# A change to a kernel

A Trainium2 kernel in raw Bass. Each change is traced through the code before it is run; then its result is given, and at the end why.

## The inputs

From the reference program:

~~~python
kernel_name = 'mk_recurrent_d1_jaxref_r8_0b3c7f'
~~~

The reference program's inputs, by name, type and shape:

~~~text
L0_attn_hidden_states: float32 [2, 1024, 512]
L0_attn_Wq: float32 [4096, 512]
L0_attn_Wk: float32 [1024, 512]
L0_attn_Wv: float32 [1024, 512]
L0_attn_Wo: float32 [512, 4096]
L0_attn_Wg: float32 [4096, 512]
L0_attn_Win: float32 [32, 512]
L0_attn_dt_bias: float32 [32]
L0_attn_A_log_bias: float32 [32]
L0_attn_gnorm_w: float32 [128]
L0_ffn_gate: float32 [8, 16]
L0_ffn_kernel: float32 [512, 512]
L0_ffn_bias: float32 [512]
L0_ffn_lora_A: float32 [16, 32, 512]
L0_ffn_lora_B: float32 [16, 512, 32]
L0_ffn_lora_A_shared: float32 [32, 512]
L0_ffn_lora_B_shared: float32 [512, 32]
~~~

## The kernel

This version passes the check below. Parts that the changes do not touch are left out, as marked.

~~~python
from contextlib import ExitStack
import numpy as np
import concourse.bass as bass
from concourse import mybir
from concourse.alu_op_type import AluOpType as ALU
ACT = mybir.ActivationFunctionType
F32 = mybir.dt.float32
F32R = mybir.dt.float32r
P = 128
BATCH, SEQ, HID = 2, 1024, 512
HEADS, GROUPS, D = 32, 8, 128
R = HEADS // GROUPS
KT = HID // P
C = 128
CH = SEQ // C
UNIT = 512
CU = UNIT // C
STEPS = GROUPS * CH
NLORA, RANK = 16, 32
LB = 4
NT = NLORA * RANK // P
KERN = 4
QGKV, WO = 10, 4
SLABS = QGKV + WO
STREAM = KERN + GROUPS * SLABS
RING = 4
SLOT = [m % RING for m in range(SLABS)]
PER_GROUP = [SLOT.count(r) for r in range(RING)]
USES = [1 + len(range(r, QGKV, RING)) + PER_GROUP[r] * (GROUPS - 1) + 1 for r in range(RING)]
BACK = [2, 2, 6, 6] + [RING] * (SLABS - RING)
LN_EPS = 1e-5
RMS_EPS = 1e-5
G_MIN = -43.0
FILL = -1e30
def after(k):
    return k + 2
def build(nc, x, wstream, kern, win, lora_a, lora_b, shared_a, shared_b, gate, dt_bias, a_log, gnorm,
          bias, cos_t, sin_t, cos_n, sin_n, consts, out):
    ctx = ExitStack()
    with ctx:
        def sb(name, cols, dt=F32, rows=P):
            return ctx.enter_context(nc.sbuf_tensor(name, [rows, cols], dt))
        def sem(name):
            return ctx.enter_context(nc.semaphore(name))
        gl_dram = nc.dram_tensor("gate_layer", (BATCH * SEQ, HID), F32, kind="Internal").ap()
        cum_dram = nc.dram_tensor("decay_rows", (BATCH * 2 * P, C), F32, kind="Internal").ap()
# ... lines 47 to 60 left out
        scal_all = sb("scal_all", 4 * CH * HEADS)
        ahead = sb("ahead", 2 * CH * R)
        scal = sb("scal", 2 * CH * R)
        gnc = sb("gnc", 1)
# ... lines 65 to 94 left out
        pS, pY, pZ, pC, pO, pQ, pG, pK = [
            ctx.enter_context(nc.psum_tensor(n, [P, 512], F32))
# ... lines 97 to 102 left out
        def slab(w, k):
            return w[:, k * 512:(k + 1) * 512]
        def chunk_of(v, s):
            return v[:, s // CU, :, (s % CU) * C:(s % CU + 1) * C]
        def heads(t):
            return t.rearrange("p (h t) -> p h t", h=R)
        ahead_v = ahead[:, :].rearrange("p (k c h) -> p k c h", k=2, c=CH)
        scal_v = scal[:, :].rearrange("p (k c h) -> p k c h", k=2, c=CH)
        NEG, W = range(2)
        DT, CD = range(2)
# ... lines 113 to 132 left out
        SA, SB, SX, SW = 4, 6, 10, 12
# ... lines 134 to 146 left out
        act_names = ("vs_hi", "s_hi", "w_hi", "expg", "decay", "q_hi", "ysq", "ysq_hi", "v32", "v_hi", "kn_hi",
                     "ln_ss", "rms", "kt_hi", "y_hi", "exp_gate", "ln_gate", "sigm")
        (a_vsh, a_sh, a_wh, a_eg, a_dec, a_qh, a_y2, a_y2h, a_v, a_vh, a_knh, a_ln, a_r, a_kth, a_yh,
         a_e, a_u, a_sg) = act_sems = [sem("act_" + n) for n in act_names]
        dve_names = ("scal", "negg", "s_decayed", "vs_lo", "s_lo", "rope", "w_lo", "acc", "krope", "k32",
                     "v_lo", "kn_lo", "state", "kt_lo", "ysq_lo", "ygated", "gclamp")
        (v_scal, v_neg, v_sf, v_vsl, v_sl, v_rope, v_wl, v_acc, v_kr, v_k, v_vl, v_knl, v_st,
         v_ktl, v_y2l, v_yg, v_gc) = dve_sems = [sem("dve_" + n) for n in dve_names]
        pool_names = ("mask", "qsum", "q_lo", "q_decayed", "gated_rms", "y_lo", "silu")
        (g_mask, g_q, g_ql, g_qe, g_t, g_yl, g_silu) = pool_sems = [sem("pool_" + n) for n in pool_names]
        ln_stat, ln_mv, ln_lnv, ln_rstd, ln_xn, ln_tr, ln_xh, ln_xl = [
# ... lines 158 to 166 left out
        def replaced(s, last):
            if s < 2:
                return [(QGKV + h, h) for h in (2 * s, 2 * s + 1)]
            if s < CH - 1 and not last:
                return [(2 * (s - 2) + i, WO + 2 * (s - 2) + i) for i in range(2)]
            return []
        def prologue_order():
            return list(enumerate([8, 9, 0, 1, 2, 3, 4, 5, 6, 7]))
# ... lines 175 to 180 left out
        def a_cat(w):
            return w[:, SA * 512:(SA + 2) * 512].rearrange("p (m r) -> p m r", r=2 * RANK)
# ... lines 183 to 185 left out
        def x_hi(f, act, b, i):
            act.wait_ge(ln_tr, after(b * CH + i))
            f(xh_v[:, :, i * C:(i + 1) * C], [pS, pY][i % 2][:, :].rearrange("p (k t) -> p k t", k=KT), ACT.Copy
              ).then_inc(ln_xh, 1)
        def credit(eng, sems):
            for s_ in sems:
                eng.sem_inc(s_, 1)
        @block.sync
        def _(sp):
# ... lines 195 to 198 left out
            def decay_rows(c, T, row):
                if c > 0:
                    sp.wait_ge(a_eg, after(T + c - 2))
                    sp.wait_ge(g_mask, after(T + c - 2))
                sp.dma_start(gb[:, (c % 2) * 512:(c % 2 + 1) * 512],
                             cum_rows[bass.ds(row, 1), :].to_broadcast([P, R * C])).then_inc(gb_in[c % 2], 16)
            def slab_load(n, slot, back, src):
                if back:
                    sp.wait_ge(v_wl, after(n - back))
                sp.dma_start(raw[:, slot * 512:(slot + 1) * 512], src).then_inc(raw_in[slot], 16)
            def steps(b, g, last):
                T = b * STEPS + g * CH
                N = b * STREAM + KERN + g * SLABS + QGKV
                row = b * (CH * GROUPS) + g
                for s in range(CH):
                    ms = [m for _, m in (replaced(0, last) if s == 0 else []) + replaced(s + 1, last)]
                    if s > 0:
                        decay_rows(s + 1, T, row + (s + 1) * GROUPS if s < CH - 1 else row + 1
                                   ) if not (last and s == CH - 1) else None
                    for m in ms:
                        slab_load(N + m, SLOT[m], BACK[m], wstream[bass.ds((g * SLABS + QGKV + m) * P, P), :])
                    if s == 0:
                        decay_rows(1, T, row + GROUPS)
# ... lines 222 to 273 left out
        def _(pe):
            credit(pe, pe_sems + [ln_tr, ax_pe, gl_pe])
            def mm(o, l, r, start, stop):
                return nc.tensor.matmul(o, l, r, start=start, stop=stop)
            def mm3(o, lh_, ll_, rh_, rl_, start, stop):
                mm(o, lh_, rh_, start, False)
                mm(o, lh_, rl_, False, False)
                return mm(o, ll_, rh_, False, stop)
            def scores(t):
                pe.wait_ge(a_qh, after(t)); pe.wait_ge(g_ql, after(t))
                pe.wait_ge(a_kth, after(t)); pe.wait_ge(v_ktl, after(t))
                pe.wait_ge(v_sf, after(t - 1))
                mm3(pS[:, :], kth[:, :], ktl[:, :], qh[:, :], ql[:, :], True, True).then_inc(pe_s, 1)
            def project(bank, k, usb, h_sem, task):
                for kt in range(KT):
                    cols = slice(k * 512 + kt * P, k * 512 + (kt + 1) * P)
                    tok = slice(usb * UNIT, (usb + 1) * UNIT)
                    last = mm3(bank[:, :], wh[:, cols], wl[:, cols], xh_v[:, kt, tok], xl_v[:, kt, tok],
                               kt == 0, kt == KT - 1)
                last.then_inc(h_sem, 1)
            def queries(p, h, usb, n):
                if n is not None:
                    pe.wait_ge(v_wl, after(n))
                pe.wait_ge(v_rope, after(p - 1))
                project(pQ, 2 * h, usb, pe_q, p)
            def gates(p, h, usb, n):
                if n is not None:
                    pe.wait_ge(v_wl, after(n))
                pe.wait_ge(v_gc, after(p - 1))
                project(pG, 2 * h + 1, usb, pe_g, p)
            def keys_values(c, tile, n):
                if n is not None:
                    pe.wait_ge(v_wl, after(n))
                pe.wait_ge(a_kth, after(c - 1)); pe.wait_ge(v_ktl, after(c - 1))
                tok = slice(tile * C, (tile + 1) * C)
                for kt in range(KT):
                    cols = slice(8 * 512 + kt * 256, 8 * 512 + (kt + 1) * 256)
                    last = mm3(pK[:, 0:256], xh_v[:, kt, tok], xl_v[:, kt, tok], wh[:, cols], wl[:, cols],
                               kt == 0, kt == KT - 1)
                last.then_inc(pe_kv, 1)
            def key_transpose(c):
                pe.wait_ge(v_k, after(c)); pe.wait_ge(a_v, after(c))
                nc.tensor.transpose(pK[:, 256:384], k32[:, :], ident).then_inc(pe_kt, 1)
# ... lines 317 to 330 left out
            def chunk_state(t):
                pe.wait_ge(a_knh, after(t)); pe.wait_ge(v_knl, after(t))
                pe.wait_ge(a_vsh, after(t)); pe.wait_ge(v_vsl, after(t))
                pe.wait_ge(v_st, after(t - 1))
                mm3(pC[:, :], knh[:, :], knl[:, :], vsh[:, :], vsl[:, :], True, True).then_inc(pe_cs, 1)
            def sum_squares(t):
                pe.wait_ge(a_y2h, after(t)); pe.wait_ge(v_y2l, after(t))
                mm(pZ[:, :], ones_r[:, :], sh[:, :], True, False)
                mm(pZ[:, :], ones_r[:, :], sl[:, :], False, True).then_inc(pe_ss, 1)
            def output(t, n):
                pe.wait_ge(a_yh, after(t)); pe.wait_ge(g_yl, after(t))
                pe.wait_ge(v_acc, after(t - 1))
                for h in range(R):
                    if n is not None:
                        pe.wait_ge(v_wl, after(n + h))
                    cols = slice(h * C, (h + 1) * C)
                    w = slice((QGKV + h) * 512, (QGKV + h + 1) * 512)
                    last = mm3(pO[:, :], yh[:, cols], yl[:, cols], wh[:, w], wl[:, w], h == 0, h == R - 1)
                last.then_inc(pe_o, 1)
            def steps(b, g, first, last):
                T = b * STEPS + g * CH
                N = b * STREAM + KERN + g * SLABS + QGKV
                for s in range(CH):
                    t = T + s
                    ahead = not (last and s >= CU)
                    usb = 1 if s < CU else 0
                    scores(t)
                    if ahead:
                        queries(t + CU, s % CU, usb, None if s < CU else N + WO + 2 * (s - CU))
                    if not (last and s == CH - 1):
                        keys_values(t + 1, (s + 1) % CH, N + WO + 9 if s == CH - 1 else None)
                    attention(t, s)
                    if not (first and s == 0):
                        output(t - 1, N if s == 1 else None)
                    sum_squares(t)
                    chunk_state(t)
                    if not (last and s == CH - 1):
                        key_transpose(t + 1)
                    if ahead:
                        gates(t + CU, s % CU, usb, None if s < CU else N + WO + 2 * (s - CU) + 1)
                if last:
                    output(T + CH - 1, None)
# ... lines 373 to 463 left out
        def _(act):
# ... lines 465 to 468 left out
            def f(o, i, func, **kw):
                return nc.scalar.activation(o, i, func, **kw)
            def w_hi_at(n, slot, loaded, k, scale=1.0):
                act.wait_ge(raw_in[slot], loaded)
                f(slab(wh, k), raw[:, slot * 512:(slot + 1) * 512], ACT.Copy, scale=scale).then_inc(a_wh, 1)
            def w_hi_first(b, base, m, k):
                w_hi_at(base + m, m % RING, 16 * (b * USES[m % RING] + 2 + m // RING), k)
            def w_hi(b, g, N, m, k):
                slot = SLOT[m]
                nth = [j for j in range(SLABS) if SLOT[j] == slot].index(m)
                before = 1 + len(range(slot, QGKV, RING))
                w_hi_at(N + m, slot, 16 * (b * USES[slot] + before + g * PER_GROUP[slot] + nth + 1), k,
                        gnc[:, 0:1] if m < WO else 1.0)
            def state_values(t, s):
                act.wait_ge(a_v, after(t))
                act.wait_ge(pe_cs, after(t - 1))
                for h in range(R):
                    last = f(vsh[:, h * D:(h + 1) * D], v32, ACT.Copy, scale=ahead_v[:, W, s, h:h + 1])
                last.then_inc(a_vsh, 1)
            def scores_hi(t):
                act.wait_ge(v_sf, after(t))
                act.wait_ge(pe_ss, after(t - 1))
                f(sh[:, :], dec[:, :], ACT.Copy).then_inc(a_sh, 1)
            def exp_cum(c, par, T):
                act.wait_ge(gb_in[par % 2], 8 * T + 16 * (par // 2 + 1))
                act.wait_ge(g_qe, after(c - 1))
                f(eg[:, :], gb[:, (par % 2) * 512:(par % 2 + 1) * 512], ACT.Exp).then_inc(a_eg, 1)
            def decay(c, cc):
                act.wait_ge(g_mask, after(c))
                for h in range(R):
                    last = f(dec[:, h * C:(h + 1) * C], dec[:, h * C:(h + 1) * C], ACT.Exp,
                             bias=ahead_v[:, NEG, cc, h:h + 1])
                last.then_inc(a_dec, 1)
            def q_hi(c, s):
                act.wait_ge(pe_s, after(c - 1))
                f(heads(qh[:, :]), chunk_of(q_v, s), ACT.Copy).then_inc(a_qh, 1)
            def y_square(t):
                act.wait_ge(pe_y, after(t))
                act.wait_ge(a_yh, after(t - 1)); act.wait_ge(g_yl, after(t - 1))
                f(yw[:, :], pY[:, :], ACT.Square).then_inc(a_y2, 1)
                f(sh[:, :], pY[:, :], ACT.Square).then_inc(a_y2h, 1)
            def values(c):
                act.wait_ge(pe_kv, after(c))
                act.wait_ge(v_vsl, after(c - 1))
                act.wait_ge(v_vl, after(c - 1))
                f(kv32[:, :], pK[:, 0:2 * P], ACT.Copy).then_inc(a_v, 1)
            def values_hi(c):
                act.wait_ge(a_v, after(c))
                act.wait_ge(pe_y, after(c - 1))
                f(vh[:, :], v32, ACT.Copy).then_inc(a_vh, 1)
            def keys_hi(c):
                act.wait_ge(v_k, after(c))
                act.wait_ge(pe_cs, after(c - 1))
                f(knh[:, :], k32[:, :], ACT.Copy).then_inc(a_knh, 1)
            def keys_t_hi(c):
                act.wait_ge(pe_kt, after(c))
                act.wait_ge(pe_s, after(c - 1))
                f(kth[:, :], pK[:, 256:384], ACT.Copy).then_inc(a_kth, 1)
            def rms(t):
                act.wait_ge(pe_ss, after(t))
                f(yw[:, :], pZ[:, :], ACT.Ln, scale=1.0 / D, bias=eps_rms).then_inc(a_ln, 1)
                act.wait_ge(a_ln, after(t))
                f(yw[:, :], yw[:, :], ACT.Exp, scale=-0.5).then_inc(a_r, 1)
            def y_hi(t):
                act.wait_ge(v_yg, after(t))
                act.wait_ge(pe_o, after(t - 1))
                f(yh[:, :], yw[:, :], ACT.Copy).then_inc(a_yh, 1)
            def sigmoid(pre, sig, sems, k, ready, free):
                e_, u_, s_ = sems
                act.wait_ge(ready, after(k))
                if free is not None:
                    act.wait_ge(free[0], after(free[1]))
                f(sig[:, :], pre[:, :], ACT.Exp, scale=-1.0).then_inc(e_, 1)
                act.wait_ge(e_, after(k))
                f(sig[:, :], sig[:, :], ACT.Ln, bias=1.0).then_inc(u_, 1)
                act.wait_ge(u_, after(k))
                f(sig[:, :], sig[:, :], ACT.Exp, scale=-1.0).then_inc(s_, 1)
            def gate_sigmoid(p):
                sigmoid(gcb, sg, (a_e, a_u, a_sg), p, v_gc, (g_silu, p - 1))
            def steps(b, g, last):
                T = b * STEPS + g * CH
                N = b * STREAM + KERN + g * SLABS + QGKV
                for s in range(CH):
                    t = T + s
                    new = replaced(s, last)
                    nxt = not (last and s == CH - 1)
                    scores_hi(t)
                    if nxt:
                        exp_cum(t + 1, s + 1, T)
                    if s == 1:
                        for k, m in new:
                            w_hi(b, g, N, m, k)
                    if nxt:
                        if s == CH - 1:
                            act.wait_ge(v_neg, after(b * GROUPS + g + 1))
                        decay(t + 1, (s + 1) % CH)
                        if s % CU < CU - 1:
                            q_hi(t + 1, (s + 1) % CH)
                        values(t + 1)
                    y_square(t)
                    if nxt:
                        values_hi(t + 1)
                        if s % CU == CU - 1:
                            act.wait_ge(g_q, after(t + CU))
                            q_hi(t + 1, (s + 1) % CH)
                    if s >= 2 and new:
                        if s == CH - 2:
                            act.wait_ge(pe_kv, after(t + 1))
                        else:
                            act.wait_ge(pe_g, after(t + CU - 2))
                        for k, m in new:
                            w_hi(b, g, N, m, k)
                    rms(t)
                    if nxt:
                        keys_t_hi(t + 1)
                        keys_hi(t + 1)
                        state_values(t + 1, (s + 1) % CH)
                    if s == 0:
                        act.wait_ge(pe_o, after(T - 1))
                        for k, m in new:
                            w_hi(b, g, N, m, k)
                    y_hi(t)
                    if not (last and s >= CU):
                        gate_sigmoid(t + CU)
            with act.Fori(0, BATCH) as b:
                act.wait_ge(cst_in, 6 * 16)
                act.wait_ge(p0_const, 1)
                for i in range(CH):
                    n = b * CH + i
                    act.wait_ge(ln_mv, after(n))
                    f(rstd[:, i % 2:i % 2 + 1], mv[:, i % 2, 1:2], ACT.Ln, bias=eps_ln).then_inc(ln_lnv, 1)
                    act.wait_ge(ln_lnv, after(n))
                    f(rstd[:, i % 2:i % 2 + 1], rstd[:, i % 2:i % 2 + 1], ACT.Exp, scale=-0.5).then_inc(ln_rstd, 1)
                    if i >= 1:
                        x_hi(f, act, b, i - 1)
                x_hi(f, act, b, CH - 1)
                act.wait_ge(lora_in, (b + 1) * 160)
                f(wh[:, SW * 512:SW * 512 + KT * HEADS], win32, ACT.Copy).then_inc(p0["win_hi"], 1)
                act.wait_ge(p0["logits"], b + 1)
                f(dtT[:, 0:512], pC[0:HEADS, :], ACT.Copy)
                f(dtT[:, 512:1024], pO[0:HEADS, :], ACT.Copy).then_inc(p0["logits_sb"], 1)
                act.wait_ge(p0["a_eff"], b + 1)
                f(a_cat(wh)[:, :, 0:RANK], pQ[:, :].rearrange("p (m r) -> p m r", r=RANK), ACT.Copy)
                for kt in range(KT):
                    f(a_cat(wh)[:, kt * LB:(kt + 1) * LB, RANK:2 * RANK],
                      ash[:, kt, :].unsqueeze(1).to_broadcast([P, LB, RANK]), ACT.Copy)
                act.wait_ge(p0["b_eff"], b + 1)
                for q in range(LB):
                    f(wh[0:RANK, (SB + q) * 512:(SB + q + 1) * 512], pG[q * RANK:(q + 1) * RANK, :], ACT.Copy)
                for q in range(LB):
                    last = f(wh[RANK:2 * RANK, (SB + q) * 512:(SB + q + 1) * 512], bsh, ACT.Copy)
                last.then_inc(p0["ab_hi"], 1)
                for k in range(KERN):
                    w_hi_at(b * STREAM + k, k, USES[k] * 16 * b + 16, k)
                for q in range(LB):
                    act.wait_ge(ax_pe, after(b * LB + q))
                    f(wh[0:64, SX * 512 + q * 256:SX * 512 + (q + 1) * 256], [pC, pZ][q % 2][0:64, 0:256],
                      ACT.Copy).then_inc(ax_hi, 1)
                act.wait_ge(p0["z"], b + 1)
                f(tr[:, 0:256], tq[:, 0:256], ACT.Abs).then_inc(p0["abs"], 1)
                act.wait_ge(p0["abs"], b + 1)
                f(eg[:, 0:256], tr[:, 0:256], ACT.Exp, scale=-1.0).then_inc(p0["u"], 1)
                f(expA, expA, ACT.Exp).then_inc(p0["exp_a"], 1)
                act.wait_ge(p0["w"], b + 1)
                f(tr[:, 256:512], eg[:, 256:512], ACT.Ln).then_inc(p0["ln_w"], 1)
                def tile_sigmoid(i):
                    n = b * CH + i
                    sigmoid(gl_pre[i % 2], gl_sig[i % 2], (gl_e, gl_u, gl_s), n, gl_c,
                            (gl_g, n - 2) if i >= 2 else None)
                tile_sigmoid(0)
                tile_sigmoid(1)
                act.wait_ge(p0["cum"], b + 1)
                f(k_cum, pS[:, 0:256], ACT.Copy).then_inc(p0["cum_sb"], 1)
                tile_sigmoid(2)
                tile_sigmoid(3)
                act.wait_ge(p0["last"], b + 1)
                f(eg[:, 0:256], pO[:, 0:256], ACT.Copy).then_inc(p0["rows_sb"], 1)
                f(cd_all, pY[:, 0:256], ACT.Exp).then_inc(p0["chunk_decay"], 1)
                act.wait_ge(p0["rest"], b + 1)
                f(rest, rest, ACT.Exp).then_inc(p0["exp_rest"], 1)
                for i in range(4, CH):
                    tile_sigmoid(i)
                base, P0 = b * STREAM + KERN, b * STEPS
                act.wait_ge(gl_pe, after(b * CH + CH - 1))
                order = prologue_order()
                for m, k in order[0:4]:
                    w_hi_first(b, base, m, k)
                values(P0)
                values_hi(P0)
                keys_hi(P0)
                for m, k in order[4:6]:
                    w_hi_first(b, base, m, k)
                act.wait_ge(cum_out, (b + 1) * 32)
                exp_cum(P0, 0, P0)
                gate_sigmoid(P0)
                keys_t_hi(P0)
                act.wait_ge(v_neg, after(b * GROUPS))
                state_values(P0, 0)
                for m, k in order[6:8]:
                    w_hi_first(b, base, m, k)
                gate_sigmoid(P0 + 1)
                for m, k in order[8:10]:
                    w_hi_first(b, base, m, k)
                gate_sigmoid(P0 + 2)
                act.wait_ge(g_q, after(P0 + CU - 1))
                q_hi(P0, 0)
                decay(P0, 0)
                gate_sigmoid(P0 + 3)
                steps(b, 0, False)
                with act.Fori(1, GROUPS - 1) as g:
                    steps(b, g, False)
                steps(b, GROUPS - 1, True)
        @block.vector
        def _(dve):
            credit(dve, dve_sems + [ln_stat, ln_mv, ln_xn, ln_xl, ax_lo, gl_z, gl_c, fin_m])
            tt = nc.vector.tensor_tensor
            stt = nc.vector.scalar_tensor_tensor
            def minus(o, whole, hi):
                return tt(o, whole, hi.bitcast(F32), ALU.subtract)
            def w_lo(n, slot, k, scale=None):
                dve.wait_ge(a_wh, after(n))
                src = raw[:, slot * 512:(slot + 1) * 512]
                if scale is None:
                    minus(slab(wl, k), src, slab(wh, k)).then_inc(v_wl, 1)
                else:
                    stt(out=slab(wl, k), in0=src, scalar=scale, in1=slab(wh, k).bitcast(F32),
                        op0=ALU.mult, op1=ALU.subtract).then_inc(v_wl, 1)
            def decayed_scores(t, s):
                dve.wait_ge(pe_s, after(t)); dve.wait_ge(a_dec, after(t))
                for h in range(R):
                    c = slice(h * C, (h + 1) * C)
                    last = stt(out=dec[:, c], in0=pS[:, c], scalar=scal_v[:, DT, s, h:h + 1], in1=dec[:, c],
                               op0=ALU.mult, op1=ALU.mult)
                last.then_inc(v_sf, 1)
            def state_values_lo(t, s):
                dve.wait_ge(a_vsh, after(t))
                for h in range(R):
                    c = slice(h * D, (h + 1) * D)
                    last = stt(out=vsl[:, c], in0=v32, scalar=ahead_v[:, W, s, h:h + 1],
                               in1=vsh[:, c].bitcast(F32), op0=ALU.mult, op1=ALU.subtract)
                last.then_inc(v_vsl, 1)
            def scores_lo(t):
                dve.wait_ge(a_sh, after(t)); dve.wait_ge(v_sf, after(t))
                minus(sl[:, :], dec[:, :], sh[:, :]).then_inc(v_sl, 1)
            def rope(p, usb):
                dve.wait_ge(pe_q, after(p))
                dve.wait_ge(g_q, after(p - 1))
                tok = slice(usb * UNIT, (usb + 1) * UNIT)
                tt(tq[:, :], pQ[:, :], cosT[:, tok], ALU.mult)
                tt(tr[0:64, :], pQ[64:128, :], sinT[64:128, tok], ALU.mult)
                tt(tr[64:128, :], pQ[0:64, :], sinT[0:64, tok], ALU.mult).then_inc(v_rope, 1)
            def accumulate(t, c, first):
                dve.wait_ge(pe_o, after(t)); dve.wait_ge(v_acc, after(t - 1))
                a = acc[:, c * 512:(c + 1) * 512]
                if first:
                    nc.vector.tensor_copy(a, pO[:, :]).then_inc(v_acc, 1)
                else:
                    tt(a, pO[:, :], a, ALU.add).then_inc(v_acc, 1)
            def key_rope(c, cc):
                dve.wait_ge(a_v, after(c))
                cs = cosN[:, cc * 64:(cc + 1) * 64].unsqueeze(1).to_broadcast([P, 2, 64])
                tt(ka[:, :].rearrange("p (a d) -> p a d", a=2), kv32[:, 0:P].rearrange("p (a d) -> p a d", a=2),
                   cs, ALU.mult)
                tt(kb[:, 0:64], kv32[:, 64:128], sinN[:, cc * P:cc * P + 64], ALU.mult)
                tt(kb[:, 64:128], kv32[:, 0:64], sinN[:, cc * P + 64:(cc + 1) * P], ALU.mult).then_inc(v_kr, 1)
                dve.wait_ge(v_kr, after(c))
                dve.wait_ge(pe_kt, after(c - 1)); dve.wait_ge(a_knh, after(c - 1))
                tt(k32[:, :], ka[:, :], kb[:, :], ALU.add).then_inc(v_k, 1)
            def values_lo(c):
                dve.wait_ge(a_v, after(c)); dve.wait_ge(a_vh, after(c))
                minus(vl[:, :], v32, vh[:, :]).then_inc(v_vl, 1)
            def keys_lo(c):
                dve.wait_ge(a_knh, after(c))
                minus(knl[:, :], k32[:, :], knh[:, :]).then_inc(v_knl, 1)
            def keys_t_lo(c):
                dve.wait_ge(a_kth, after(c))
                minus(ktl[:, :], pK[:, 256:384], kth[:, :]).then_inc(v_ktl, 1)
            def state(t, s):
                dve.wait_ge(pe_cs, after(t)); dve.wait_ge(v_st, after(t - 1))
                if s == 0:
                    nc.vector.tensor_copy(st32[:, :], pC[:, :]).then_inc(v_st, 1)
                    return
                for h in range(R):
                    c = slice(h * D, (h + 1) * D)
                    last = stt(out=st32[:, c], in0=st32[:, c], scalar=scal_v[:, CD, s, h:h + 1], in1=pC[:, c],
                               op0=ALU.mult, op1=ALU.add)
                last.then_inc(v_st, 1)
            def gated(t):
                dve.wait_ge(g_t, after(t))
                tt(yw[:, :], pY[:, :], yw[:, :], ALU.mult).then_inc(v_yg, 1)
            def gate_clamp(p):
                dve.wait_ge(pe_g, after(p))
                dve.wait_ge(g_silu, after(p - 1))
                nc.vector.tensor_scalar(gcb[:, :], pG[:, :], G_MIN, None, ALU.max).then_inc(v_gc, 1)
            def scalars(dst, first, b, g, done):
                nc.vector.tensor_copy(
                    dst[:, :].rearrange("p (m h) -> p m h", h=R),
                    scal_all[:, first * 256:(first + 2) * 256].rearrange("p (m h) -> p m h", h=HEADS)
                    [:, :, bass.ds(g * R, R)]).then_inc(done, 1)
                dve.wait_ge(done, after(b * GROUPS + g))
            def steps(b, g, first, last):
                T = b * STEPS + g * CH
                N = b * STREAM + KERN + g * SLABS + QGKV
                for s in range(CH):
                    t = T + s
                    if s == 0:
                        dve.wait_ge(v_st, after(t - 1))
                        scalars(scal, 2, b, g, v_scal)
                    new = replaced(s, last)
                    nxt = not (last and s == CH - 1)
                    decayed_scores(t, s)
                    scores_lo(t)
                    if s == CH - 1 and not last:
                        dve.wait_ge(a_dec, after(t)); dve.wait_ge(a_vsh, after(t))
                        scalars(ahead, 0, b, g + 1, v_neg)
                    if s == 1:
                        for k, m in new:
                            w_lo(N + m, SLOT[m], k, gnc[:, 0:1])
                    if not (last and s >= CU):
                        rope(t + CU, 1 if s < CU else 0)
                    if nxt:
                        key_rope(t + 1, (s + 1) % CH)
                    dve.wait_ge(a_y2, after(t)); dve.wait_ge(a_y2h, after(t))
                    minus(sl[:, :], yw[:, :], sh[:, :]).then_inc(v_y2l, 1)
                    if nxt:
                        values_lo(t + 1)
                    if s >= 2:
                        for k, m in new:
                            w_lo(N + m, SLOT[m], k)
                    if not (first and s == 0):
                        accumulate(t - 1, (s - 1) % CH, first)
                    state(t, s)
                    if nxt:
                        keys_t_lo(t + 1)
                        keys_lo(t + 1)
                        state_values_lo(t + 1, (s + 1) % CH)
                    if s == 0:
                        for k, m in new:
                            w_lo(N + m, SLOT[m], k, gnc[:, 0:1])
                    gated(t)
                    if not (last and s >= CU):
                        gate_clamp(t + CU)
                if last:
                    accumulate(T + CH - 1, CH - 1, False)
            nc.vector.memset(eps_ln, LN_EPS)
            nc.vector.memset(eps_rms, RMS_EPS).then_inc(p0_const, 1)
            with dve.Fori(0, BATCH) as b:
                dve.wait_ge(cst_in, 6 * 16)
                def statistics(i):
                    n = b * CH + i
                    dve.wait_ge(x_in[i % 2], b * (CH // 2 * 16) + 16 * (i // 2 + 1))
                    dve.wait_ge(ln_mv, after(n - 1))
                    nc.vector.bn_stats(stats[:, i % 2, :], xt[i % 2]).then_inc(ln_stat, 1)
                    dve.wait_ge(ln_stat, after(n))
                    dve.wait_ge(ln_rstd, after(n - 1))
                    dve.sem_inc(passed, 1)
                    nc.vector.bn_aggr(mv[:, i % 2, :], stats[:, i % 2, :]).then_inc(ln_mv, 1)
                def x_lo(i):
                    dve.wait_ge(ln_xh, after(b * CH + i))
                    o = xl_v[:, :, i * C:(i + 1) * C]
                    minus(o, [pS, pY][i % 2][:, :].rearrange("p (k t) -> p k t", k=KT),
                          xh_v[:, :, i * C:(i + 1) * C]).then_inc(ln_xl, 1)
                statistics(0)
                for i in range(CH):
                    n = b * CH + i
                    if i < CH - 1:
                        statistics(i + 1)
                    dve.wait_ge(ln_rstd, after(n))
                    dve.wait_ge(ln_mv, after(n))
                    if i >= 2:
                        dve.wait_ge(ln_tr, after(n - 2))
                    nc.vector.tensor_scalar(xn[i % 2], xt[i % 2], mv[:, i % 2, 0:1], rstd[:, i % 2:i % 2 + 1],
                                            ALU.subtract, ALU.mult).then_inc(ln_xn, 1)
                    if i >= 1:
                        x_lo(i - 1)
                x_lo(CH - 1)
                dve.wait_ge(lora_in, (b + 1) * 160)
                dve.wait_ge(p0["win_hi"], b + 1)
                minus(wl[:, SW * 512:SW * 512 + KT * HEADS], win32, wh[:, SW * 512:SW * 512 + KT * HEADS]
                      ).then_inc(p0["win_lo"], 1)
                for t in range(NT):
                    last = tt(mix[:, t, :].rearrange("p (b r) -> p b r", r=RANK),
                              gateP[:, t, :].unsqueeze(2).to_broadcast([P, LB, RANK]),
# ... lines 852 to 893 left out
                stt(out=dt, in0=z, scalar=0.0, in1=d, op0=ALU.max, op1=ALU.add).then_inc(p0["dt"], 1)
                dve.wait_ge(p0["dt"], b + 1); dve.wait_ge(p0["exp_a"], b + 1)
                stt(out=gb[:, 512:768].rearrange("p (c h) -> p c h", c=CH),
                    in0=dt.rearrange("p (c h) -> p c h", c=CH), scalar=-1.0,
                    in1=expA.unsqueeze(1).to_broadcast([P, CH, HEADS]), op0=ALU.mult, op1=ALU.mult
                    ).then_inc(p0["g"], 1)
                def pre_silu(i):
                    n = b * CH + i
                    dve.wait_ge(gl_pe, after(n))
                    if i >= 2:
                        dve.wait_ge(gl_g, after(n - 2))
                    tt(gl_pre[i % 2][:, :], gl_bank[i % 2][:, :], biasB, ALU.add).then_inc(gl_z, 1)
                    dve.wait_ge(gl_z, after(n))
                    nc.vector.tensor_scalar(gl_pre[i % 2][:, :], gl_pre[i % 2][:, :], G_MIN, None, ALU.max
                                            ).then_inc(gl_c, 1)
                pre_silu(0)
                pre_silu(1)
                dve.wait_ge(p0["cum_sb"], b + 1)
                nc.vector.tensor_scalar(neg_all, k_cum, -1.0, None, ALU.mult
                                        ).then_inc(p0["neg_cum"], 1)
                pre_silu(2)
                pre_silu(3)
                dve.wait_ge(p0["last"], b + 1); dve.wait_ge(p0["chunk_decay"], b + 1)
                tt(rest, pY[:, 0:256], k_cum, ALU.subtract).then_inc(p0["rest"], 1)
                dve.wait_ge(p0["exp_rest"], b + 1)
                tt(w_all, rest, dt, ALU.mult).then_inc(p0["w_state"], 1)
                for i in range(4, CH):
                    pre_silu(i)
                base, P0 = b * STREAM + KERN, b * STEPS
                order = prologue_order()
                dve.wait_ge(p0["neg_cum"], b + 1); dve.wait_ge(p0["w_state"], b + 1)
                dve.wait_ge(p0["chunk_decay"], b + 1)
                dve.wait_ge(a_dec, after(P0 - 1)); dve.wait_ge(a_vsh, after(P0 - 1))
                scalars(ahead, 0, b, 0, v_neg)
                nc.vector.memset(acc[:, (CH - 1) * 512:CH * 512], 0.0)
                for m_, k in order[0:4]:
                    w_lo(base + m_, m_ % RING, k)
                key_rope(P0, 0)
                values_lo(P0)
                keys_lo(P0)
                for m_, k in order[4:6]:
                    w_lo(base + m_, m_ % RING, k)
                for s_ in gl_out:
                    dve.wait_ge(s_, (b + 1) * (CH // 2 * 16))
                rope(P0, 0)
                gate_clamp(P0)
                keys_t_lo(P0)
                state_values_lo(P0, 0)
                for m_, k in order[6:8]:
                    w_lo(base + m_, m_ % RING, k)
                rope(P0 + 1, 0)
                gate_clamp(P0 + 1)
                for m_, k in order[8:10]:
                    w_lo(base + m_, m_ % RING, k)
                rope(P0 + 2, 0)
                gate_clamp(P0 + 2)
                rope(P0 + 3, 0)
                gate_clamp(P0 + 3)
                steps(b, 0, True, False)
                with dve.Fori(1, GROUPS - 1) as g:
                    steps(b, g, False, False)
                steps(b, GROUPS - 1, False, True)
                dve.wait_ge(v_acc, after(b * STEPS + STEPS - 1))
                for i in range(CH):
                    dve.wait_ge(fin_in[i], (b + 1) * 32)
                    q = q32[:, i * 512:(i + 1) * 512]
                    tt(q, acc[:, i * 512:(i + 1) * 512], q, ALU.mult).then_inc(fin_m, 1)
        @block.gpsimd
        def _(pool):
            credit(pool, pool_sems + [gl_g, fin_a])
            tt = nc.gpsimd.tensor_tensor
            def mask(c, par, T):
                pool.wait_ge(gb_in[par % 2], 8 * T + 16 * (par // 2 + 1))
                pool.wait_ge(a_sh, after(c - 1)); pool.wait_ge(v_sl, after(c - 1))
                pool.sem_inc(passed, 1)
                nc.gpsimd.affine_select(
                    out=dec[:, :], in_=gb[:, (par % 2) * 512:(par % 2 + 1) * 512], compare_op=ALU.is_ge,
                    fill=FILL, base=0, pattern=[[0, R], [1, C]], channel_multiplier=-1).then_inc(g_mask, 1)
            def q_sum(p, par, h):
                pool.wait_ge(v_rope, after(p))
                tt(q_v[:, par, h, :], tq[:, :], tr[:, :], ALU.add).then_inc(g_q, 1)
            def q_lo(c, s):
                pool.wait_ge(a_qh, after(c))
                pool.wait_ge(pe_s, after(c - 1))
                tt(heads(ql[:, :]), chunk_of(q_v, s), heads(qh[:, :]).bitcast(F32), ALU.subtract
                   ).then_inc(g_ql, 1)
            def q_decayed(c, s):
                pool.wait_ge(a_eg, after(c)); pool.wait_ge(g_ql, after(c))
                q = chunk_of(q_v, s)
                tt(q, q, heads(eg[:, :]), ALU.mult).then_inc(g_qe, 1)
            def gated_rms(t, s):
                pool.wait_ge(a_r, after(t))
                tt(heads(yw[:, :]), heads(yw[:, :]), chunk_of(s_v, s), ALU.mult).then_inc(g_t, 1)
            def y_lo(t):
                pool.wait_ge(a_yh, after(t))
                pool.wait_ge(v_yg, after(t)); pool.wait_ge(pe_o, after(t - 1))
                tt(yl[:, :], yw[:, :], yh[:, :].bitcast(F32), ALU.subtract).then_inc(g_yl, 1)
            def silu(p, par, h):
                pool.wait_ge(a_sg, after(p))
                tt(s_v[:, par, h, :], gcb[:, :], sg[:, :], ALU.mult).then_inc(g_silu, 1)
            def steps(b, g, last):
                T = b * STEPS + g * CH
                for s in range(CH):
                    t = T + s
                    ahead = not (last and s >= CU)
                    par = 1 if s < CU else 0
                    nxt = not (last and s == CH - 1)
                    if nxt:
                        mask(t + 1, s + 1, T)
                    if ahead:
                        pool.wait_ge(pe_y, after(t - 1))
                        q_sum(t + CU, par, s % CU)
                    if nxt:
                        q_lo(t + 1, (s + 1) % CH)
                        q_decayed(t + 1, (s + 1) % CH)
                    if s % CU == 0:
                        pool.wait_ge(g_silu, after(t + CU - 1))
                    gated_rms(t, s)
                    y_lo(t)
                    if ahead:
                        silu(t + CU, par, s % CU)
            with pool.Fori(0, BATCH) as b:
                for i in range(CH):
                    n = b * CH + i
                    pool.wait_ge(gl_s, after(n))
                    pool.wait_ge(gl_c, after(n))
                    if i >= 2:
                        pool.wait_ge(gl_out[i % 2], b * (CH // 2 * 16) + i // 2 * 16)
                    tt(gl_res[i % 2][:, :], gl_pre[i % 2][:, :], gl_sig[i % 2][:, :], ALU.mult).then_inc(gl_g, 1)
                P0 = b * STEPS
                pool.wait_ge(gl_s, after(b * CH + CH - 1))
                mask(P0, 0, P0)
                for h in range(R):
                    q_sum(P0 + h, 0, h)
                    if h == R - 1:
                        q_lo(P0, 0)
                        q_decayed(P0, 0)
                    silu(P0 + h, 0, h)
                steps(b, 0, False)
                with pool.Fori(1, GROUPS - 1) as g:
                    steps(b, g, False)
                steps(b, GROUPS - 1, True)
                for i in range(CH):
                    n = b * CH + i
                    pool.wait_ge(fin_m, after(n))
                    q = q32[:, i * 512:(i + 1) * 512]
                    tt(q, q, s32[:, i * 512:(i + 1) * 512], ALU.add).then_inc(fin_a, 1)
def kernel(**inputs):
    import concourse.bacc as bacc
    from concourse.bass_utils import run_bass_kernel_spmd as run
    f32 = np.float32
    a = {k.replace("L0_attn_", "").replace("L0_ffn_", "f_"): np.asarray(v) for k, v in inputs.items()}
    def by_head(w):
        return w.reshape(-1, R if w.shape[0] == HEADS * D else 1, D, KT, P).transpose(0, 1, 4, 3, 2)
    wq, wg = by_head(a["Wq"]), by_head(a["Wg"])
    wk, wv = by_head(a["Wk"])[:, 0], by_head(a["Wv"])[:, 0]
    kv = np.stack([wk, wv], axis=3).reshape(GROUPS, P, 2, 512).transpose(0, 2, 1, 3)
    qg = np.stack([wq, wg], axis=2).reshape(GROUPS, 2 * R, P, 512)
    wo = a["Wo"].T.reshape(GROUPS, R, P, HID)
    stream = np.concatenate([qg, kv, wo], axis=1).reshape(GROUPS * SLABS * P, 512)
    inv = (1.0 / np.power(f32(10000.0), np.arange(0, D, 2, dtype=f32) / f32(D))).astype(f32)
    ang = np.arange(SEQ, dtype=f32)[:, None] * inv
    cos, sin = np.cos(ang.astype(np.float64)).astype(f32), np.sin(ang.astype(np.float64)).astype(f32)
    cos_t = np.concatenate([cos, cos], axis=1).T
    sin_t = np.concatenate([sin, -sin], axis=1).T
    cos_n = cos.reshape(CH, C, 64).transpose(1, 0, 2).reshape(C, CH * 64)
    sin_n = np.concatenate([-sin, sin], axis=1).reshape(CH, C, P).transpose(1, 0, 2).reshape(C, CH * P)
    i = np.arange(P)
    consts = np.concatenate([np.eye(P), i[:, None] <= i[None, :], np.repeat((i == P - 1)[:, None], P, 1),
                             np.ones((P, P)), (i % RANK)[:, None] == np.arange(RANK)], axis=1).astype(f32)
    arrays = {
        "x": a["hidden_states"].reshape(BATCH * SEQ, HID),
        "wstream": stream,
        "kern": a["f_kernel"],
        "win": a["Win"].reshape(HEADS, KT, P).transpose(2, 1, 0).reshape(P, KT * HEADS),
        "lora_a": a["f_lora_A"].reshape(NLORA * RANK, HID),
        "lora_b": a["f_lora_B"].transpose(0, 2, 1).reshape(NLORA * RANK, HID),
        "shared_a": a["f_lora_A_shared"].reshape(RANK, KT, P).transpose(2, 1, 0).reshape(P, KT * RANK),
        "shared_b": a["f_lora_B_shared"].T,
        "gate": np.repeat(a["f_gate"].reshape(BATCH, LB, NT, P // RANK).transpose(0, 3, 2, 1), RANK, axis=1
                          ).reshape(BATCH * P, NT * LB),
        "dt_bias": a["dt_bias"].reshape(1, HEADS),
        "a_log": a["A_log_bias"].reshape(1, HEADS),
        "gnorm": a["gnorm_w"].reshape(P, 1),
        "bias": a["f_bias"].reshape(1, HID),
# ... lines 1079 to 1082 left out
    for name, v in arrays.items():
        maps[name] = np.ascontiguousarray(v)
        args.append(nc.dram_tensor(name, maps[name].shape, F32, kind="ExternalInput").ap())
    out = nc.dram_tensor("out", (BATCH * SEQ, HID), F32, kind="ExternalOutput").ap()
# ... lines 1087 to 1090 left out
~~~

## The check

Each version is built for the chip and then run in the instruction-level simulator with its race detector on. The run must end, and the outputs must be finite and agree with the reference within bounds. A version can fail by a data race, a semaphore race, a deadlock, NaN or inf, wrong values, a read of memory that it has not written, or a refusal by the build. The simulator fills memory that was never written with NaN and refuses most reads of bytes that still belong to an earlier tile. The race detector takes semaphore waits and drains, with what follows from them, as order. Queue order serves between TensorE's matmuls and transposes, except in the row-tile case below; on another engine it does not order a compute instruction's write after an earlier compute instruction's read, whatever the distance. It also counts as data races, when nothing orders them, two engines on one PSUM bank and 32-partition quadrant, reads included; two matmuls from different row tiles of one tiling mode into one bank and quadrant; and two Pool instructions in which different Q7 cores both read or both write the same 16 partitions, the cores being counted from each operand's start partition. A wait on an engine's compute instruction covers its earlier compute instructions. Most reads of SBUF or PSUM bytes last written under another tensor's name are refused, padding included.

## Change 1, to the kernel above

~~~diff
--- before.py
+++ after.py
@@ -553,11 +553,13 @@
                     new = replaced(s, last)
                     nxt = not (last and s == CH - 1)
                     scores_hi(t)
-                    if nxt:
-                        exp_cum(t + 1, s + 1, T)
                     if s == 1:
                         for k, m in new:
                             w_hi(b, g, N, m, k)
+                    if not (last and s > CU):
+                        gate_sigmoid(t + CU - 1)
+                    if nxt:
+                        exp_cum(t + 1, s + 1, T)
                     if nxt:
                         if s == CH - 1:
                             act.wait_ge(v_neg, after(b * GROUPS + g + 1))
@@ -588,8 +590,6 @@
                         for k, m in new:
                             w_hi(b, g, N, m, k)
                     y_hi(t)
-                    if not (last and s >= CU):
-                        gate_sigmoid(t + CU)
             with act.Fori(0, BATCH) as b:
                 act.wait_ge(cst_in, 6 * 16)
                 act.wait_ge(p0_const, 1)
@@ -673,7 +673,6 @@
                 act.wait_ge(g_q, after(P0 + CU - 1))
                 q_hi(P0, 0)
                 decay(P0, 0)
-                gate_sigmoid(P0 + 3)
                 steps(b, 0, False)
                 with act.Fori(1, GROUPS - 1) as g:
                     steps(b, g, False)
@@ -777,9 +776,10 @@
                     new = replaced(s, last)
                     nxt = not (last and s == CH - 1)
                     decayed_scores(t, s)
+                    state_values_lo(t, s)
                     scores_lo(t)
                     if s == CH - 1 and not last:
-                        dve.wait_ge(a_dec, after(t)); dve.wait_ge(a_vsh, after(t))
+                        dve.wait_ge(a_dec, after(t)); dve.wait_ge(v_vsl, after(t))
                         scalars(ahead, 0, b, g + 1, v_neg)
                     if s == 1:
                         for k, m in new:
@@ -801,7 +801,6 @@
                     if nxt:
                         keys_t_lo(t + 1)
                         keys_lo(t + 1)
-                        state_values_lo(t + 1, (s + 1) % CH)
                     if s == 0:
                         for k, m in new:
                             w_lo(N + m, SLOT[m], k, gnc[:, 0:1])
@@ -938,7 +937,6 @@
                 rope(P0, 0)
                 gate_clamp(P0)
                 keys_t_lo(P0)
-                state_values_lo(P0, 0)
                 for m_, k in order[6:8]:
                     w_lo(base + m_, m_ % RING, k)
                 rope(P0 + 1, 0)
@@ -1000,6 +998,8 @@
                     nxt = not (last and s == CH - 1)
                     if nxt:
                         mask(t + 1, s + 1, T)
+                    if not (last and s > CU):
+                        silu(t + CU - 1, 1 if 0 < s <= CU else 0, (s - 1) % CU)
                     if ahead:
                         pool.wait_ge(pe_y, after(t - 1))
                         q_sum(t + CU, par, s % CU)
@@ -1010,8 +1010,6 @@
                         pool.wait_ge(g_silu, after(t + CU - 1))
                     gated_rms(t, s)
                     y_lo(t)
-                    if ahead:
-                        silu(t + CU, par, s % CU)
             with pool.Fori(0, BATCH) as b:
                 for i in range(CH):
                     n = b * CH + i
@@ -1028,7 +1026,8 @@
                     if h == R - 1:
                         q_lo(P0, 0)
                         q_decayed(P0, 0)
-                    silu(P0 + h, 0, h)
+                    else:
+                        silu(P0 + h, 0, h)
                 steps(b, 0, False)
                 with pool.Fori(1, GROUPS - 1) as g:
                     steps(b, g, False)
~~~

### Trace

1. The hunks in order.
- ACT steps: `exp_cum(t + 1, …)` moves below the s == 1 `w_hi` (eg, gb, a_eg). `gate_sigmoid(t + CU - 1)` is added before it under `not (last and s > CU)` (gcb, sg, a_e, a_u, a_sg). The step-end `gate_sigmoid(t + CU)` goes.
- ACT prologue: `gate_sigmoid(P0 + 3)` goes.
- DVE steps: `state_values_lo(t, s)` enters after `decayed_scores` (vsl, vsh, v32, ahead, v_vsl), the scalars wait changes from a_vsh to v_vsl, and the late call goes.
- DVE prologue: `state_values_lo(P0, 0)` goes.
- Pool steps: `silu(t + CU - 1, …)` enters after `mask` (s_v, g_silu), and the late call goes.
- Pool prologue: silu for h = 3 goes.

2. Does each sigmoid task still occur exactly once and in order? ACT prologue gives P0, P0+1, P0+2. Group step s gives T+s+3: s=0 gives T+3, s=1 gives T+4, s=7 gives T+10, which is the next group's T+2. The last group runs s=0..4, ending at T+7. The next batch restarts at P0. Counts are 64 per batch as before, so `after(p)` stays aligned.

3. Pool silu has the same range. Its destination: task T+j belongs at unit j//4, head j%4. s=0: j=3, `1 if 0 < s <= CU else 0` gives 0, (s-1)%4 = 3. s=1: unit 1, head 0. s=4: j=7, unit 1, head 3. s=5: j=8, next group's unit 0, head 0. s=7: unit 0, head 2. All match.

4. Is s_v complete when read? At s=0, `pool.wait_ge(g_silu, after(t + CU - 1))` needs T+3, now issued earlier in the same Pool step. At s=4 it needs T+7, likewise issued earlier. The wait supplies completion, so there is neither a hang on itself nor a race.

5. Does silu overwrite s_v while an earlier `gated_rms` still reads it? Pool queue order is not enough. silu(T+8) at s=5 overwrites unit 0, last read by `gated_rms` at T+3. It waits a_sg(T+8), which needs v_gc(T+8), issued at the end of DVE step T+4 after `gated` waited `g_t, after(t)` for T+4. That wait covers T+3's read. silu(T+4) at s=1 overwrites unit 1, last read at T-1; gate_clamp(T+4) ends DVE step T, after g_t(T). Ordered.

6. gcb and sg: `gate_clamp(p)` waits `g_silu, after(p - 1)`, and silu waited a_sg, so both readers of gcb are finished. gate_sigmoid waits `(g_silu, p - 1)` before rewriting sg. Each in-place ACT stage waits for the former one (a_e, a_u).

7. Can the earlier gate chain form a cycle? ACT step t waits v_gc(t+3), from the end of DVE step t-1, which needs pe_g(t+3) (end of PE step t-1) and g_silu(t+2) (Pool step t-1, after mask). Pool's silu(t+2) needs a_sg(t+2) from ACT step t-1, before `exp_cum`. That in turn needs only DVE step t-2. Within DVE step t-1, `gated(t-1)` needs g_t, hence a_r(t-1), issued in ACT step t-1. Nothing there waits on ACT step t.

8. Within step t: Pool's mask(t+1) needs a_sh(t), incremented by `scores_hi(t)` before gate_sigmoid, and v_sl(t). Then silu(t+3) needs a_sg(t+3). Then q_sum, q_lo and q_decayed follow. ACT's decay(t+1) needs g_mask(t+1), issued before silu. At s%4 == 3 ACT waits g_q(t+4), from q_sum after silu(t+3), already served. exp_cum waits g_qe(t), from Pool step t-1. No cycle.

9. At s=1 `w_hi` now precedes exp_cum(T+2). Its slabs are requested by the sync engine in its step 0, ahead of decay_rows(1), with BACK 6 on v_wl of earlier tasks. They do not need a_eg(T+2). The wh overwrite is covered by the `pe_o, after(T - 1)` wait at s=0.

10. Prologue. Pool h=3 runs q_sum, then q_lo(P0), which waits a_qh(P0). ACT reaches q_hi after gate_sigmoid(P0+2) and g_q(P0+3). rope(P0+3) follows gate_clamp(P0+2), which needs silu(P0+1). gate_clamp(P0+3) needs silu(P0+2), issued before q_sum(P0+3). Step 0 then does sigmoid and silu for P0+3. PE's prologue lines are left out, so any wait there is not judged.

11. state_values_lo(t) in DVE step t. Inputs: a_vsh(t) comes from ACT step t-1, after state_values waited pe_cs(t-1). So vsl is free of chunk_state(t-1), and vsh is ready. v32 is still chunk t's: `values(t+1)` waits `v_vsl, after(c - 1)`, that is v_vsl(t). Could that hang? DVE reaches it after decayed_scores(t), which needs pe_s(t) and a_dec(t), both independent of values(t+1). chunk_state(t) waits v_vsl(t), late in PE step t. No cycle.

12. vsh overwrite: state_values(t+1) waits pe_cs(t), and chunk_state(t) waited v_vsl(t), so DVE's read of vsh is finished.

13. ahead: at s=7, was the a_vsh wait needed? `dve.wait_ge(v_vsl, after(t))` waits for the DVE reads of W at s=7, and that instruction itself waited a_vsh(t), so ACT's reads are covered; a_dec(t) covers NEG. The old values are no longer needed afterwards, since state_values_lo(t) has run. In the next step s=0 uses the new ahead after the `done` wait inside scalars. ACT waited v_neg before its reads.

14. At the batch boundary the prologue scalars wait a_dec and a_vsh of P0-1, while DVE read ahead in state_values_lo(P0-1), now in the final step s=7. The final `v_acc` wait follows pe_o(T+7), which follows a_yh(T+7), which follows v_yg(T+7), a later DVE instruction than that read. Covered.

15. dec: scores_lo still waits v_sf and a_sh; the inserted operation writes vsl only. The new DVE call is a known scalar_tensor_tensor with the same operands, so it is legal. attention and the PE prologue are partly left out and are not judged.

16. Weighing: no fault is found. The riskiest new access is the final-step ahead rewrite, closed by `dve.wait_ge(v_vsl, after(t))`, and next silu's s_v overwrite, closed through `gated`'s g_t wait ahead of gate_clamp. The forecast is that the version passes, with the remaining doubt in unprinted lines.

Verdict before the run: it passes the check (chance of passing: 88 in 100).

### Result

The version passed the check.

## Why change 1 passed

A near version failed with a data race:

~~~text
RaceCondition: Single-core race (core 0)
WRITE(ahead) without proper synchronization with prior op READ(ahead) which is DVE instruction #329, but this WRITE is only synchronized with DVE instructions through #328.
Prior Instruction I-6180 : DVE TensorScalarPtr wait:S[act_vs_hi]>=R[DVE_tmp_5943] out=[dt.float32r@vsl_set:[[512, 128], [1, 128]]] in=[dt.float32@kv32_set+128:[[256, 128], [1, 128]], dt.float32@ahead_set+60:[[64, 128], [1, 1]], dt.float32@vsh_set:[[512, 128], [1, 128]]] op0=AluOpType.mult reverse0=False op1=AluOpType.subtract reverse1=False apply_transpose=False is_tensor_scalar_addr=False is_scalar_tensor_tensor=True is_tensor_tensor_scan=False negate_second_output=False 
[cut]
~~~

From that version to this one:

~~~diff
--- before.py
+++ after.py
@@ -780,5 +780,5 @@
                     scores_lo(t)
                     if s == CH - 1 and not last:
-                        dve.wait_ge(a_dec, after(t)); dve.wait_ge(a_vsh, after(t))
+                        dve.wait_ge(a_dec, after(t)); dve.wait_ge(v_vsl, after(t))
                         scalars(ahead, 0, b, g + 1, v_neg)
                     if s == 1:
~~~

The weak place is the rewrite of `ahead` at `s == CH - 1`. `state_values_lo(t, s)` now reads `ahead_v[:, W, s, h:h + 1]` on the Vector engine shortly before `scalars(ahead, 0, b, g + 1, v_neg)` writes the same tensor there. The check's rule is that queue order on an engine other than TensorE does not order a compute instruction's write after an earlier compute instruction's read.

In the kernel before the change, chunk T+7's call came late in step 6, before `gated` and `gate_clamp`. The `dve.wait_ge(v_sf, after(t))` in step 7's `scores_lo` therefore covered it, because a wait on an engine's compute instruction covers its earlier compute instructions.

The change puts the call behind the `v_sf` increment, so that wait no longer reaches it. `dve.wait_ge(v_vsl, after(t))` does: `v_vsl` is raised by the last of the four reads. That read had waited for `a_vsh`, so ScalarE's reads of W are covered too, and `a_dec` covers those of NEG.

The near version kept the `a_vsh` wait, which orders only ScalarE's reads. Its message names the read at `ahead_set+60`, which is (1·8 + 7)·4: W, s = 7, h = 0. That is instruction #329, while the write was ordered only through #328, likely the last `decayed_scores` instruction, which raises `v_sf`. Neither version's behaviour on a chip is shown (not run).

The trace in hindsight. The forecast was right. Step 13 decided it: it asked whether replacing the `a_vsh` wait loses anything, and closed both engines' reads with `v_vsl`. Step 14 closed the same read at the batch boundary.

Step 7 is false where it says the sigmoid "needs only DVE step t-2". `gate_sigmoid(t + 2)` also waits `(g_silu, p - 1)`, which is `silu(t + 1)` from Pool step t-2. It also queues behind `scores_hi(t - 1)`, which waits `v_sf` from DVE step t-1. No cycle follows, since that increment comes early in step t-1.

The result settles step 10's doubt about PE's left-out prologue, and step 15's about `attention`, for the simulator only.

To carry over. When a Vector read is moved past the semaphore increment whose wait had covered it, check that a later Vector write of the same bytes waits on an increment at or after that read, or that an explicit drain stands between them; a wait on another engine's earlier instruction does not cover it under this check.
